# A change to a kernel

A Trainium2 kernel in raw Bass. Each change is traced through the code before it is run; then its result is given, and at the end why.

## The inputs

From the reference program:

~~~python
kernel_name = 'mk_adaln_ffn_d2_seqx_r4_7b47c7'
~~~

The reference program's inputs, by name, type and shape:

~~~text
x: float32 [16, 256, 256]
fside_16xSxS_0: float32 [16, 256, 256]
cond_64: float32 [16, 64]
mask_BxS_bk0: bool [16, 256]
L0_cond_g_in: float32 [256]
L0_cond_null_attn_bias: float32 [16]
L0_cond_Wq: float32 [256, 1024]
L0_cond_Wkv: float32 [256, 128]
L0_cond_Wo: float32 [1024, 256]
L0_cond_g_out: float32 [256]
L0_ffn_router_w: float32 [8, 256]
L0_ffn_W1: float32 [8, 256, 1024]
L0_ffn_b1: float32 [8, 1024]
L0_ffn_W2: float32 [8, 1024, 256]
L0_ffn_b2: float32 [8, 256]
L1_cond_wt: float32 [8, 256]
L1_cond_wg: float32 [8, 64]
L1_cond_w_gate: float32 [8, 256, 128]
L1_cond_w_up: float32 [8, 256, 128]
L1_cond_w_down: float32 [8, 128, 256]
L1_cond_sw_gate: float32 [256, 256]
L1_cond_sw_up: float32 [256, 256]
L1_cond_sw_down: float32 [256, 256]
L1_ffn_gate_w: float32 [8, 256]
L1_ffn_gate_b: float32 [8]
L1_ffn_expert_w: float32 [8, 256, 256]
L1_ffn_expert_b: float32 [8, 256]
~~~

## The kernel

This version passes the check below. Parts that the changes do not touch are left out, as marked.

~~~python
import numpy as np
def kernel_body(
    nc, x, side, cond_t, null_kv, mask, g_in, null_bias, wq, wkv, wo, router_t,
    w1, b1, w2, b2, wt_t, wg_t, moe_gate, moe_up, moe_down, sw_gate, sw_up, sw_down,
    gate_w_t, gate_b, expert_w_t, expert_b, g_out, out,
):
    from contextlib import ExitStack
    import concourse.bass as bass
    from concourse import mybir
    F32 = mybir.dt.float32
    BF16 = mybir.dt.bfloat16
    F16 = mybir.dt.float16
# ... lines 13 to 17 left out
    P = 128
    B, S, D = 16, 256, 256
    KD = D // P
# ... lines 21 to 23 left out
    H, DH = 16, 64
    INNER = H * DH
    NPAIR = H // 2
# ... lines 27 to 30 left out
    QL = S // 4
    KEY0 = S - QL
    LW = QL + 1
    NTW = B // 2
# ... lines 35 to 38 left out
    TILES_L = (B * QL + E0 + E0 * (P - 1)) // P
# ... lines 40 to 51 left out
    with ctx:
        def sb(name, shape, dt=F32):
            return ctx.enter_context(nc.sbuf_tensor(name, shape, dt))
        def sem(name):
            return ctx.enter_context(nc.semaphore(name))
        psum = ctx.enter_context(nc.psum_tensor("psum", [P, 8, 512], F32))
        bank = [psum[:, k, :] for k in range(8)]
# ... lines 59 to 64 left out
            def take(self, *shape, rows=P):
                n = int(np.prod(shape))
                ap = self.base[0:rows, self.at:self.at + n]
                self.at += n
                assert self.at <= self.base.shape[1], self.at
                if len(shape) == 2:
                    ap = ap.rearrange("p (a b) -> p a b", b=shape[1])
                if len(shape) == 3:
                    ap = ap.rearrange("p (a b c) -> p a b c", b=shape[1], c=shape[2])
                return ap
        ident = sb("ident", [P, P])
        ones = sb("ones", [P, P])
        before = sb("before", [P, P])
# ... lines 78 to 96 left out
        A = Arena(arena)
        wq_s = A.take(KD, INNER)
        wkv_r = A.take(KD, 2 * DH)
        wk_s = A.take(KD, P)
        wv_s = A.take(KD, DH)
        wo_s = A.take(NPAIR, D)
# ... lines 103 to 106 left out
        L = Arena(arena)
        L.at = A.at
# ... lines 109 to 111 left out
        q_t = A.take(NPAIR, S)
        k_t = A.take(1 + S)
        v_s = A.take(NB, DH)
        v_last = A.take(NB, DH)
        null_v = A.take(DH)
# ... lines 117 to 122 left out
        p_last = A.take(NB, 2, NPAIR)
        nmax = A.take(NSIM, 2)
        psum_row = A.take(NPR, 2)
        rinv = A.take(NPR, 2)
        at_t = A.take(NPAIR, S)
        mask_u8 = A.take(B * S // 4, rows=1).bitcast(U8)
        bias_l = L.take(NPAIR, LW)
        x_l = L.take(NTW, D)
        o_l = L.take(NTW + 1, D)
        h_l = L.take(NTW + 1, D)
        xn_l = L.take(D)
# ... lines 134 to 140 stand in the diff
        at_l = L.take(NPAIR, P)
        at_null = L.take(P)
        nm_l = [L.take(NPAIR) for _ in range(2)]
        rs_l = [L.take(NPAIR) for _ in range(2)]
        st_l = L.take(NTW + 1, 6)
        mv_l = L.take(NTW + 1, 2)
        rstd_l = L.take(NTW + 1)
        ht_l = tokens[:, 0:NTW + 1, :]
        pen_u8 = L.take(B * QL // 4).bitcast(U8)
        pen_l = L.take(B, QL)
        bias_p = [L.take(NPAIR, LW) for _ in range(2)]
# ... lines 152 to 189 left out
        slot = sb("slot", [P, NC])
# ... lines 191 to 260 left out
        assert E0 * NF * D + Z.at >= L.at
# ... lines 262 to 356 left out
        both = Q.take(E1, NC)
# ... lines 358 to 381 left out
        h_late = nc.dram_tensor("h_late", [1 + B * QL, D], F32, kind="Internal").ap()
# ... lines 383 to 389 left out
        ld_bias = sem("ld_bias")
# ... lines 391 to 406 left out
        x_ps = sem("x_ps")
        x_ev = sem("x_ev")
        k_ps = sem("k_ps")
        k_ev = sem("k_ev")
        q_ps = sem("q_ps")
        q_ev = sem("q_ev")
        v_ps = sem("v_ps")
        v_ev = sem("v_ev")
# ... lines 415 to 512 left out
        l_sub, l_e, l_p, l_t, l_tc, l_pv = simmed, exped, normed, turned, pt_ev, pv
        l_ac, l_oc, l_ht, l_htc, l_lg, late_qk = at_ev, o_ev, h_ps, h_ev, lg_ps, scores
# ... lines 515 to 555 left out
        def _(sp):
# ... lines 557 to 574 left out
            for t in range(2):
                sp.dma_start(x_l[t * QL:(t + 1) * QL, :, :], late_x[t, KEY0:S, :, :]).then_inc(ld_x[0], 16)
            for dst, src in (
                (gin[:, :], g_in), (wkv_r, wkv.rearrange("(k p) n -> p k n", p=P)),
                (wq_s, wq.rearrange("(k p) n -> p k n", p=P)), (nb_bc[:, :], null_bias.partition_broadcast(P)),
                (nk_col[0:DH, :], null_kv[0:1, :].rearrange("a d -> d a")),
                (nk_col[DH:P, :], null_kv[0:1, :].rearrange("a d -> d a")),
                (nv_col[0:DH, :], null_kv[1:2, :].rearrange("a d -> d a")),
                (nv_col[DH:P, :], null_kv[1:2, :].rearrange("a d -> d a")),
# ... lines 584 to 587 left out
            with sp.If(general):
# ... lines 589 to 594 left out
                sp.dma_start(null_v[0:1, :], null_kv[1:2, :]).then_inc(ld_bias, 16)
                sp.dma_start(bias[:, :, 1:W0], side[:, 0:P, 0:P].rearrange("h q k -> q h k")).then_inc(ld_bias, 16)
                sp.dma_start(bias[:, :, W0 + 1:SW], side[:, P:S, :].rearrange("h q k -> q h k")).then_inc(ld_bias, 16)
                sp.dma_start(wo_s, wo.rearrange("(j p) n -> p j n", p=P)).then_inc(ld_wo, 16)
                sp.dma_start(big_w[:, :], w1).then_inc(ld_w1, 16)
                sp.wait_ge(o_ps, B)
                sp.dma_start(w2_s, w2.rearrange("p (e k d) -> p e k d", e=E0, k=NF)).then_inc(ld_w2, 16)
                with sp.Fori(0, NC // 4) as r:
                    for u in range(4):
                        sp.wait_ge(hnorm, 4 * r + u + 1)
                        sp.dma_start(h_dram[bass.ds((4 * r + u) * P, P), :], h_n[u]).then_inc(h_st[u], 16)
                load_x()
            with sp.Else():
                for t in range(2):
# ... lines 609 to 615 stand in the diff
                sp.dma_start(big_w[:, :], w1).then_inc(ld_w1, 16)
                sp.wait_ge(hnorm, NTW + 1)
                sp.dma_start(h_late[0:1, :], h_l[0:1, NTW, :]).then_inc(l_hs, 16)
                sp.dma_start(h_late[1:, :].rearrange("(c p) d -> p c d", p=P), h_l[:, 0:NTW, :]).then_inc(l_hs, 16)
                sp.wait_ge(l_ht, (NTW + 2) // 2)
                sp.wait_ge(l_hs, 32)
                sp.dma_start(w2_s, w2.rearrange("p (e k d) -> p e k d", e=E0, k=NF)).then_inc(ld_w2, 16)
                sp.wait_ge(l_lg, 1)
                load_x()
            sp.wait_ge(table, 1)
            sp.wait_ge(got[0], 16)
# ... lines 627 to 634 left out
            def store_tiles(tiles, rows, late):
# ... lines 636 to 639 left out
                with sp.Fori(0, E0 // 2 if late else (tiles - 1) // 2) as r:
# ... lines 641 to 661 left out
            for k in range(KD):
                for half, src in enumerate((moe_gate, moe_up)):
# ... lines 664 to 674 left out
            with sp.Fori(0, TILES2 // RT) as r:
# ... lines 676 to 688 left out
            with sp.If(more_gates(sp)):
                with sp.Fori(0, B) as b:
# ... lines 691 to 696 left out
        def _(pool):
            pool.memset(ident[:, :], 0.0).then_inc(const, 1)
# ... lines 699 to 706 left out
            pool.affine_select(out=ident[:, :], in_=ident[:, :], compare_op=ALU.not_equal, fill=1.0, base=0,
# ... lines 708 to 724 left out
            with pool.If(general):
# ... lines 726 to 730 left out
                pool.memset(e_first[0:1, 0:1], 1.0).then_inc(gconst, 1)
                pool.memset(slot[:, :], 1.0).then_inc(slots, 1)
                pool.iota(token_i[:, :], [[P, NC]], base=0, channel_multiplier=1).then_inc(slots, 1)
                pool.memset(reserved[:, :], 0.0).then_inc(slots, 2)
                pool.wait_ge(ld_bias, 48)
                for c0 in (1, W0 + 1 + P):
                    pool.affine_select(out=bias[:, :, c0:c0 + P], in_=bias[:, :, c0:c0 + P], compare_op=ALU.is_ge, fill=-BIG,
                                       base=0, pattern=[[0, H], [-1, P]], channel_multiplier=1).then_inc(gconst, 1)
                pool.wait_ge(gsetup, NGSETUP)
                pool.sem_inc(gconst, 1)
                with pool.Fori(0, B) as b:
# ... lines 742 to 748 stand in the diff
                        pool.wait_ge(gconst, 1)
                    rows = bias_l[t * QL:(t + 1) * QL, :, 0:QL]
                    pool.affine_select(out=rows, in_=rows, compare_op=ALU.is_ge, fill=-BIG, base=0,
                                       pattern=[[0, NPAIR], [-1, QL]], channel_multiplier=1).then_inc(gconst, 1)
                pool.wait_ge(gconst, 2)
                pool.iota(token_i[:, 0:NTW], [[P, NTW]], base=1, channel_multiplier=1).then_inc(slots, 1)
                pool.wait_ge(slots, 1)
                for t in range(2):
                    pool.iota(seq_i[t * QL:(t + 1) * QL, :], [[2 * KEY0, NTW]], base=(t + 1) * KEY0, channel_multiplier=0).then_inc(slots, 1)
                pool.wait_ge(slots, 3)
                pool.iota(row_i[:, :], [[KEY0, B]], base=-CAPACITY, channel_multiplier=1).then_inc(slots, 1)
                pool.wait_ge(gsetup, 5)
                for t in range(2):
                    pool.tensor_copy(bias_p[t][:, :, QL], bias_l[:, :, QL]).then_inc(slots, 1)
                pool.wait_ge(slots, 6)
                def masked_bias(c, first):
                    for t in range(2):
                        if not first:
                            hold(pool, l_sub, 2 * c - 1 + t)
                        pool.tensor_tensor(bias_p[t][:, :, 0:QL], bias_l[:, :, 0:QL],
                                           pen_l[:, bass.ds(2 * c + t, 1), :].broadcast_to([P, NPAIR, QL]), ALU.add).then_inc(l_bp, 1)
                masked_bias(0, True)
                with pool.Fori(1, NTW) as c:
# ... lines 772 to 798 left out
            def expert_rows(rows, first):
                for i in range(first, NC):
                    c = UNIT_CHUNKS[i]
                    if i >= first + NU:
                        pool.wait_ge(a_x1, i - NU + 1)
                    gather_rows(yg[i % NU], rows, pos_i[:, c:c + 1], a_got[i % NU // 4])
                    if first:
# ... lines 806 to 812 left out
            with pool.Fori(SH_X // 2, SH_T // 2) as r:
# ... lines 814 to 840 left out
        def _(pe):
            pe.sem_inc(g_ps, 2)
            b_s, b_t, b_pv, b_a, b_b = bank[0:2], bank[2:4], bank[4:6], bank[6], bank[7]
            def project_x(b, first):
                pe.wait_ge(xnorm, b + 1)
                if not first:
                    pe.wait_ge(o_ev, b)
                for k in range(KD):
                    for n in range(NB):
                        mm = pe.transpose(b_a[:, k * S + n * P:k * S + (n + 1) * P], xn[:, n, k * P:(k + 1) * P], ident[:, :])
                mm.then_inc(x_ps, 1)
                pe.wait_ge(x_ev, b + 1)
                if not first:
                    pe.wait_ge(v_ev, b)
                for k in range(KD):
                    mm = pe.matmul(b_b[:, 0:S], wk_s[:, k, :], xn_t[:, k, 1:1 + S], start=k == 0, stop=k == KD - 1)
                mm.then_inc(k_ps, 1)
                for j in range(4):
                    bk = (b_a, b_b)[j % 2]
                    if j == 1:
                        pe.wait_ge(k_ev, b + 1)
                    if j >= 2:
                        pe.wait_ge(q_ev, 4 * b + j - 1)
                    for i in range(2):
                        for k in range(KD):
                            c = (2 * j + i) * P
                            mm = pe.matmul(bk[:, i * S:(i + 1) * S], wq_s[:, k, c:c + P], xn_t[:, k, 1:1 + S],
                                           start=k == 0, stop=k == KD - 1)
                    mm.then_inc(q_ps, 1)
            def project_v(b):
                pe.wait_ge(q_ev, 4 * b + 4)
                for n in range(NB):
                    o = b_b[:, S + n * DH:S + (n + 1) * DH]
# ... lines 874 to 877 left out
                for n in range(NB):
                    o = b_b[96:P, S + P + n * DH:S + P + (n + 1) * DH]
# ... lines 880 to 882 left out
            def qk(b, s):
                g, bk = b * H + s, b_s[s % 2]
                half = slice(DH * (s % 2), DH * (s % 2) + DH)
                if s == 0:
                    pe.wait_ge(q_ev, 4 * b + 4)
                    pe.wait_ge(k_ev, b + 1)
# ... lines 889 to 895 left out
            def turn(b, s):
# ... lines 897 to 899 left out
                for n, c0 in enumerate((0, W0, W0 + P)):
                    mm = pe.transpose(bk[:, n * P:(n + 1) * P], pn[:, s % NPN, c0:c0 + P], ident[:, :])
                mm.then_inc(turned, 1)
            def weigh(b, s):
                g, j = b * H + s, s // 2
                pe.wait_ge(pt_ev, g + 1 + T_FREE)
                if s == 0:
                    pe.wait_ge(v_ev, b + 1)
                if s % 4 == 0:
                    pe.wait_ge(at_ev, 4 * b + s // 4 + 1)
                o = b_pv[(s // 4) % 2][DH * (s % 2):DH * (s % 2) + DH, (j % 2) * S:(j % 2) * S + S]
                pe.matmul(o, v_s[:, 0, :], p_t[:, s % NPT, 0:S], start=True, stop=False)
                pe.matmul(o[:, P:S], v_s[:, 1, :], p_t[:, s % NPT, S:S + P], start=False, stop=True).then_inc(pv, 1)
            def last_keys(b):
                pe.wait_ge(normed, (b + 1) * H + NPR)
                pe.wait_ge(pt_ev, (b + 1) * H - 1 + T_FREE)
                for n in range(NB):
                    for hf in range(2):
                        mm = pe.matmul(b_t[0][DH * hf:DH * hf + DH, n * NPAIR:(n + 1) * NPAIR], v_last[96:P, n, :],
                                       p_last[96:P, n, hf, :], start=True, stop=True)
                mm.then_inc(last_ps, 1)
            def project_o(b):
                pe.wait_ge(at_done, b + 1)
                for n in range(NB):
                    for j in range(NPAIR):
                        mm = pe.matmul(b_a[:, n * D:(n + 1) * D], at_t[:, j, n * P:(n + 1) * P], wo_s[:, j, :],
                                       start=j == 0, stop=j == NPAIR - 1)
# ... lines 927 to 945 left out
            def turn_late_x(c):
                pe.wait_ge(xnorm, c + 1)
                for k in range(KD):
                    mm = pe.transpose(bank[7][:, k * P:(k + 1) * P], xn_l[:, k * P:(k + 1) * P], ident[:, :])
                mm.then_inc(x_ps, 1)
            def project_late_kv(c):
                pe.wait_ge(x_ev, c + 1)
                for k in range(KD):
                    pe.matmul(bank[7][:, 2 * P:3 * P], wk_s[:, k, :], xt_l[:, k, :], start=k == 0, stop=k == KD - 1)
                for t in range(2):
                    for k in range(KD):
# ... lines 957 to 969 stand in the diff
                        half, m, to = slice(u * DH, (u + 1) * DH), j // 2, slice(j % 2 * QL, (j % 2 + 1) * QL)
                        mm = pe.matmul(bank[2 * t + u][to, m * LW:(m + 1) * LW], q_l[half, j, t * QL:(t + 1) * QL],
                                       k_l[half, t, :], start=True, stop=True)
# ... lines 973 to 1018 stand in the diff
                for c in range(NC):
                    if c % (NC // 2) == 0:
                        pe.wait_ge(cpart, 2 * r + 1 + c // (NC // 2))
                    mm = pe.matmul(bank[6][:, 0:w], one_b, cmp_s[:, c * w:(c + 1) * w], start=c == 0, stop=c == NC - 1)
                mm.then_inc(csum, 1)
            def search_and_table():
                with pe.Fori(0, NSTEP // 3) as r:
                    for u in range(3):
                        count(3 * r + u)
                pe.wait_ge(cpart, 2 * NSTEP + 1)
                pe.matmul(bank[6][:, 0:E0], ones[:, :], part, start=True, stop=True).then_inc(csum, 1)
                for n, what in enumerate((tie, above)):
# ... lines 1031 to 1040 left out
            def late_rank_and_table():
                pe.wait_ge(l_in, 1)
                for c in range(NTW):
                    mm = pe.transpose(bank[c // 4][:, c % 4 * P:(c % 4 + 1) * P], key_l[:, c:c + 1].broadcast_to([P, P]), ident[:, :])
# ... lines 1045 to 1047 left out
                for t in range(2):
                    mm = pe.matmul(bank[2 + t][:, 0:NTW], ones[t * QL:(t + 1) * QL, :], like_null[t * QL:(t + 1) * QL, :], start=True, stop=True)
# ... lines 1050 to 1067 left out
            def rows_in(i, u, turn_no):
                hold(pe, got[u], 16 * turn_no + 16)
                pe.wait_ge(g_ev, i)
                for k in range(KD):
                    mm = pe.transpose(bank[0][:, k * P:(k + 1) * P], gath[u][:, k * P:(k + 1) * P], ident[:, :])
# ... lines 1073 to 1082 left out
            def turn_up(j, u):
# ... lines 1084 to 1086 left out
                for f in range(NF):
                    mm = pe.transpose(bank[3 + f // 4][:, (f % 4) * P:(f % 4 + 1) * P], act1[u][:, f * P:(f + 1) * P], ident[:, :])
# ... lines 1089 to 1097 left out
            def experts(tiles):
# ... lines 1099 to 1108 left out
                with pe.Fori(0, (tiles - 1) // 2) as r:
# ... lines 1110 to 1119 left out
            with pe.If(general):
# ... lines 1121 to 1130 left out
                with pe.Fori(0, B - 1) as b:
# ... lines 1132 to 1134 left out
                with pe.Fori(0, NC // 4) as r:
                    for half in range(2):
                        for u in (2 * half, 2 * half + 1):
# ... lines 1138 to 1140 left out
                            for k in range(KD):
                                mm = pe.transpose(bank[u % 2][:, k * P:(k + 1) * P], h_n[u][:, k * P:(k + 1) * P], ident[:, :])
                            mm.then_inc(h_ps, 1)
                        for u in (2 * half, 2 * half + 1):
                            c = 4 * r + u
                            pe.wait_ge(h_ev, c + 1 + 2)
                            for k in range(KD):
                                mm = pe.matmul(bank[7][:, bass.ds(c * E0, E0)], h_t[u % 2][:, k, :], router_g[:, k, 0:E0],
                                               start=k == 0, stop=k == KD - 1)
                            mm.then_inc(lg_ps, 1)
                search_and_table()
                experts(TILES)
            with pe.Else():
                pe.wait_ge(setup, NSETUP)
# ... lines 1155 to 1169 stand in the diff
                for c in range(NTW + 1):
                    pe.wait_ge(hnorm, c + 1)
                    if c == 0:
                        pe.wait_ge(l_oc, NTW + 1)
                    for k in range(KD):
                        mm = pe.transpose(bank[c // 2][:, (c % 2 * KD + k) * P:(c % 2 * KD + k + 1) * P], h_l[:, c, k * P:(k + 1) * P],
                                          ident[:, :])
                    if c % 2 or c == NTW:
                        mm.then_inc(l_ht, 1)
                for g in range(NTW // 2):
                    pe.wait_ge(l_htc, g + 1)
# ... lines 1181 to 1188 left out
                for n in range(2):
                    mm = pe.transpose(bank[5][:, n * P:(n + 1) * P], lgt_s[:, n * P:(n + 1) * P], ident[:, :])
# ... lines 1191 to 1193 left out
            def turn_x1(v):
# ... lines 1195 to 1197 left out
                for k in range(KD):
                    for n, c in enumerate(unit(v)[1]):
                        mm = pe.transpose(bank[3 * (v % 2)][:, k * S + n * P:k * S + (n + 1) * P], x2[:, c, k * P:(k + 1) * P], ident[:, :])
# ... lines 1201 to 1209 left out
            def shared_up(b, q, first):
                if not first:
                    pe.wait_ge(a_lk, 3 * (2 * b - 1 + q))
                for half, w in enumerate((sg_s, su_s)):
# ... lines 1214 to 1273 left out
            def choice_in(i, u, turn_no):
# ... lines 1275 to 1277 left out
                for k in range(KD):
                    mm = pe.transpose(bank[0][:, k * P:(k + 1) * P], c_gath[u][:, k * P:(k + 1) * P], ident[:, :])
# ... lines 1280 to 1288 left out
            def choice_turn(i, u):
# ... lines 1290 to 1292 left out
                pe.transpose(bank[1][:, 0:M1], c_mid[u], ident[:, :]).then_inc(c_mt, 1)
# ... lines 1294 to 1315 left out
            with pe.Fori(1, TILES2 // GT) as r:
# ... lines 1317 to 1322 left out
            def turn_z(b, u):
# ... lines 1324 to 1326 left out
                for k in range(KD):
                    for n in range(NB):
                        mm = pe.transpose(bank[0][:, k * S + n * P:k * S + (n + 1) * P], z_s[u][:, n, k * P:(k + 1) * P], ident[:, :])
# ... lines 1330 to 1377 left out
            with pe.Fori(1, B // RT) as r:
# ... lines 1379 to 1382 left out
            def every_expert(b, first):
                pe.wait_ge(d_back, 16 * b + 16)
                for e in range(E2):
                    if not first or e >= 2:
# ... lines 1387 to 1393 left out
            with pe.If(more_gates(pe)):
                every_expert(0, True)
                with pe.Fori(1, B) as b:
                    every_expert(b, False)
        @block.scalar
        def _(act):
            act.sem_inc(t_eva, 1)
            b_a, b_b = bank[6], bank[7]
            def copies(b):
                act.wait_ge(x_ps, b + 1)
                act.copy(xn_t[:, :, 1:1 + S], b_a.rearrange("p (k t) -> p k t", k=KD)).then_inc(x_ev, 1)
                act.wait_ge(k_ps, b + 1)
                act.copy(k_t[:, 1:1 + S], b_b[:, 0:S]).then_inc(k_ev, 1)
                for j in range(4):
                    act.wait_ge(q_ps, 4 * b + j + 1)
                    act.copy(q_t[:, 2 * j:2 * j + 2, :], (b_a, b_b)[j % 2].rearrange("p (a t) -> p a t", a=2)).then_inc(q_ev, 1)
            def attend(b, more):
                for s in range(H):
                    g = b * H + s
                    act.wait_ge(normed, g + 1)
                    act.wait_ge(simmed, g + 1 + S_FREE)
                    for n, (c0, c1) in enumerate(((0, W0), (W0, SW))):
                        a = act.activation(pr[:, s % NPR, c0:c1], sim[:, s % NSIM, c0:c1], ACT.Exp,
                                           bias=nmax[:, s % NSIM, n:n + 1], scale=-1.0,
                                           accum_out=psum_row[:, s % NPR, n:n + 1])
                    a.then_inc(exped, 1)
                if more:
# ... lines 1421 to 1453 stand in the diff
            with act.If(general):
                act.sem_inc(exped, NSIM)
                act.sem_inc(o_ev, 1)
                act.sem_inc(h_ev, 2)
                act.wait_ge(xvar, 1)
                act.activation(rstd[:, :], xmv[:, :, 1], ACT.Sqrt, bias=eps_col[:, 0:1]).then_inc(xsd, 1)
                act.wait_ge(setup, NSETUP)
                copies(0)
                with act.Fori(0, B - 1) as b:
                    attend(b, True)
                attend(B - 1, False)
                act.wait_ge(ovar, 1)
                act.activation(r_rstd, omv[:, :, 1], ACT.Sqrt, bias=eps_col[:, 0:1]).then_inc(osd, 1)
                with act.Fori(0, NC // 4) as r:
                    for u in range(4):
                        c = 4 * r + u
                        act.wait_ge(lg_ps, c + 1)
                        act.wait_ge(h_ps, c + 1 + 4)
                        act.copy(h_t[u % 2], bank[u % 2][:, 0:D].rearrange("p (k t) -> p k t", k=KD)).then_inc(h_ev, 1)
                act.wait_ge(lsub, 1)
                act.activation(ex, ex, ACT.Exp).then_inc(lexp, 1)
# ... lines 1475 to 1487 stand in the diff
                act.copy(o_l[:, NTW, :], bank[1][:, 0:D]).then_inc(l_oc, 1)
                act.wait_ge(o_ps, NTW + 1)
                act.copy(o_l[:, NTW - 1, :], bank[0][:, 0:D]).then_inc(l_oc, 1)
                act.wait_ge(ovar, 1)
                act.activation(rstd_l, mv_l[:, :, 1], ACT.Sqrt, bias=eps_col[:, 0:1]).then_inc(osd, 1)
                act.activation(act_warm[:, :], eps_col[:, :], ACT.Exp)
                act.copy(iota_l, iota_f[:, :].unsqueeze(2).broadcast_to([P, P, NTW])).then_inc(l_rep, 1)
                for m in range((NTW + 2) // 2):
                    n = min(2, NTW + 1 - 2 * m)
                    act.wait_ge(l_ht, m + 1)
                    act.copy(ht_l[:, 2 * m:2 * m + n, :], bank[m][:, 0:n * D].rearrange("p (c d) -> p c d", c=n)).then_inc(l_htc, 1)
                act.wait_ge(lt_ps, 1)
                act.copy(lgt_s, bank[6][:, 0:2 * P]).then_inc(lt_ev, 1)
                act.wait_ge(lsub, 1)
                act.activation(lex_l, lex_l, ACT.Exp).then_inc(lexp, 1)
            act.wait_ge(ld_b, 32)
            act.wait_ge(table, 1)
            def up_copy(i, u):
                act.wait_ge(up_ps, i + 1)
                act.copy(act1[u].rearrange("p (a f) -> p a f", a=2), psum[:, 1:3, :]).then_inc(up_ev, 1)
# ... lines 1508 to 1514 left out
            def experts(tiles):
                up_copy(0, 0)
                with act.Fori(0, (tiles - 1) // 2) as r:
# ... lines 1518 to 1528 left out
            def copy_x1(v):
                act.wait_ge(a_t, v + 1)
                act.copy(p_s[:, unit(v)[0], :], bank[3 * (v % 2)].rearrange("p (k t) -> p k t", k=KD)).then_inc(a_tc, 1)
            def copy_shared(b):
                act.wait_ge(a_d, b + 1)
                act.copy(p_s[:, unit(b)[0], :], bank[6].rearrange("p (n d) -> p n d", n=NB)).then_inc(a_dc, 1)
            def copy_up(b, q):
# ... lines 1536 to 1541 left out
                act.copy(gu[q][:, S:], up[:, S:]).then_inc(a_lk, 1)
# ... lines 1543 to 1560 left out
            act.copy(iota_rep, iota_f[:, :].unsqueeze(2).broadcast_to([P, P, NTC])).then_inc(rep_ok, 1)
            act.wait_ge(lsub, 2)
            act.activation(gex, gex, ACT.Exp, scale=0.5).then_inc(lexp, 1)
# ... lines 1564 to 1566 left out
            def choice_step(i, u, turn_no):
                static = isinstance(i, int)
                if not static or i < TILES2:
                    act.wait_ge(c_g, i + 1)
                    act.copy(c_gt[u], bank[0][:, 0:D].rearrange("p (k t) -> p k t", k=KD)).then_inc(c_gc, 1)
                if not static or 4 <= i:
# ... lines 1573 to 1576 left out
                    act.copy(c_y[w], bank[5][:, 0:D]).then_inc(c_yc, 1)
                if not static or 1 <= i < TILES2 + 1:
                    v = (u - 1) % RT
                    act.wait_ge(c_up, i)
                    act.copy(c_leak[v], bank[2 + v][:, 0:M1]).then_inc(c_lk, 1)
            for i in range(3 * RT):
                choice_step(i, i % RT, i // RT)
            with act.Fori(3, TILES2 // RT) as r:
# ... lines 1585 to 1595 left out
            def gates(b, u):
                act.wait_ge(d_sub, b + 1)
                act.activation(fdiff[u], ftop[u][:, 1:2], ACT.Tanh, bias=ftop[u][:, 0:1], scale=-1.0)
                act.copy(flogs[:, bass.ds(b, 1), :].rearrange("p a e -> p (a e)"), flog[u]).then_inc(d_exp, 1)
# ... lines 1600 to 1618 left out
            with act.Fori(1, B // RT) as r:
# ... lines 1620 to 1623 left out
            def every_expert(b, first):
                for e in range(E2):
                    act.wait_ge(d_e, 2 * B + E2 * b + e + 1)
                    if not first or e >= 2:
                        act.wait_ge(f_r, E2 * b + e - 1)
                    act.activation(ge[e % 2].rearrange("p n d -> p (n d)"), bank[2 + e % 2], ACT.Gelu).then_inc(d_ge, 1)
            with act.If(more_gates(act)):
                act.wait_ge(d_ch, 11)
                act.activation(flower, flower, ACT.Exp, scale=2.0).then_inc(d_exp, 1)
                every_expert(0, True)
                with act.Fori(1, B) as b:
                    every_expert(b, False)
        @block.vector
        def _(dve):
# ... lines 1638 to 1645 left out
            def scale_weights():
# ... lines 1647 to 1650 left out
                for k in range(KD):
                    dve.tensor_scalar(wq_s[:, k, :], wq_s[:, k, :], gin[:, k:k + 1], DH ** -0.5, ALU.mult, ALU.mult).then_inc(setup, 1)
                    for half in range(2):
                        dve.tensor_scalar(wk_s[:, k, half * DH:(half + 1) * DH], wkv_r[:, k, 0:DH], gin[:, k:k + 1], None,
                                          ALU.mult)
                    dve.tensor_scalar(wv_s[:, k, :], wkv_r[:, k, DH:], gin[:, k:k + 1], None, ALU.mult).then_inc(setup, 1)
                    dve.tensor_scalar(router_g[:, k, 0:E0], router[:, k, :], gout[:, k:k + 1], None, ALU.mult).then_inc(setup, 1)
            def general_setup():
# ... lines 1659 to 1668 left out
                dve.wait_ge(ld_bias, 48)
# ... lines 1670 to 1679 left out
            def normalise_x(b, first):
                if not first:
                    dve.wait_ge(x_ps, b)
# ... lines 1683 to 1687 left out
            def copy_v(b):
                dve.wait_ge(v_ps, b + 1)
                dve.tensor_copy(v_last[96:P, :, :], b_b[96:P, S + P:2 * S].rearrange("p (n d) -> p n d", n=NB))
                dve.tensor_copy(v_s[:, :, :], b_b[:, S:S + P].rearrange("p (n d) -> p n d", n=NB)).then_inc(v_ev, 1)
            def biased(b, s):
# ... lines 1693 to 1695 left out
                for n, (c0, c1) in enumerate(((0, W0), (W0, SW))):
# ... lines 1697 to 1712 left out
            def attend(b, more):
# ... lines 1714 to 1722 left out
                        normalise_x(b + 1, False)
                invert(b, H - 1)
                copy_pt(b, H - 2)
                copy_pt(b, H - 1)
                copy_at(b, 3)
                dve.wait_ge(last_ps, b + 2)
                dve.wait_ge(at_ev, 4 * b + 4 + PV_FREE)
                dve.tensor_tensor(at_t[:, :, P - 1:S:P], at_t[:, :, P - 1:S:P],
                                  b_t[0][:, 0:NB * NPAIR].rearrange("p (n j) -> p j n", n=NB), ALU.add).then_inc(at_done, 1)
                if more:
                    copy_v(b + 1)
# ... lines 1734 to 1742 stand in the diff
                    at[0] += 1
                    ins.then_inc(gch0, 1)
                    hold(dve, gch0, LDV0 + LDV * c + at[0])
                def biased_late(t):
                    hold(dve, late_qk, 2 * c + t + 1)
                    hold(dve, l_bp, 2 * c + t + 1)
                    llink(dve.tensor_tensor(sim_l[t].rearrange("p (a j) w -> p a j w", a=2),
                                            psum[:, 2 * t:2 * t + 2, 0:4 * LW].rearrange("p a (j w) -> p a j w", w=LW),
                                            bias_p[t].rearrange("p (a j) w -> p a j w", a=2), ALU.add))
                    llink(dve.tensor_reduce(nm_l[t], sim_l[t], AXX, ALU.max))
                    dve.tensor_tensor(sim_l[t], sim_l[t], nm_l[t].unsqueeze(2).broadcast_to([P, NPAIR, LW]),
                                      ALU.subtract).then_inc(l_sub, 1)
                def probs(t):
                    hold(dve, l_e, 2 * c + t + 1)
                    llink(dve.tensor_reduce(rs_l[t], ex_l[t], AXX, ALU.add))
                    llink(dve.reciprocal(rs_l[t], rs_l[t]))
                    dve.tensor_tensor(ex_l[t], ex_l[t], rs_l[t].unsqueeze(2).broadcast_to([P, NPAIR, LW]),
                                      ALU.mult).then_inc(l_p, 1)
                if not last:
                    hold(dve, x_ps, c + 1)
                    normalise_late(c + 1)
# ... lines 1764 to 1776 stand in the diff
            def late_attention():
                dve.wait_ge(ld_x[0], 32)
                for c in range(NTW):
                    st = dve.bn_stats(st_l[:, c, :], x_l[:, c, :])
                st.then_inc(gch0, 1)
                dve.wait_ge(gch0, 1)
                for c in range(NTW):
                    st = dve.bn_aggr(mv_l[:, c, :], st_l[:, c, :])
                st.then_inc(xvar, 1)
                scale_weights()
                for t in range(2):
                    dve.tensor_copy(bias_l[t * DH:(t + 1) * DH, :, QL].rearrange("p (u m) -> p u m", u=2),
                                    nb_bc[t * DH:(t + 1) * DH, :].rearrange("p (m t u) -> p t u m", t=2, u=2)[:, t, :, :]).then_inc(gsetup, 1)
                dve.tensor_copy(k_l[:, :, QL], nk_col[:, 0:1].broadcast_to([P, 2])).then_inc(gsetup, 1)
                dve.tensor_scalar(at_null, ones[:, :], nv_col[:, 0:1], None, ALU.mult).then_inc(gsetup, 1)
                dve.wait_ge(l_pen, 16)
                dve.tensor_scalar(pen_l, pen_u8.rearrange("p (b k) -> p b k", b=B), BIG, -BIG, ALU.mult, ALU.add).then_inc(gsetup, 1)
                dve.wait_ge(xsd, 1)
# ... lines 1795 to 1801 stand in the diff
                with dve.Fori(1, NTW - 1) as c:
                    attend_late(c, False, False)
                attend_late(NTW - 1, False, True)
                end = LDV0 + LDV * NTW
                for k, c in enumerate((NTW, NTW - 1)):
                    dve.wait_ge(l_oc, NTW + k)
                    st = dve.bn_stats(st_l[:, c, :], o_l[:, c, :])
                st.then_inc(gch0, 1)
                dve.wait_ge(gch0, end + 1)
                for c in range(NTW + 1):
                    st = dve.bn_aggr(mv_l[:, c, :], st_l[:, c, :])
# ... lines 1813 to 1827 left out
            def general_routing():
# ... lines 1829 to 1846 left out
                def search():
# ... lines 1848 to 1868 left out
                    with dve.Fori(0, NSTEP // 3) as r:
# ... lines 1870 to 1895 left out
                link(dve.tensor_tensor(above, fin, slot[:, :].unsqueeze(1).broadcast_to(bt), ALU.mult))
                dve.sem_inc(tie_in, 1)
                link(dve.tensor_tensor(token_s[:, :], token_i[:, :], slot[:, :], ALU.mult))
# ... lines 1899 to 1908 left out
                link(dve.scalar_tensor_tensor(rank, rank, reserved[:, 0:1], slot[:, :].unsqueeze(1).broadcast_to(bt), ALU.add, ALU.mult))
# ... lines 1910 to 1925 left out
                def fill_table(blocks):
                    for m, cols in enumerate(blocks):
# ... lines 1928 to 1944 left out
            def late_routing():
                b9, b8 = [P, NTW + 1, E0], [P, NTW, E0]
                rows = psum[:, 0:2, :].rearrange("p a f -> p (a f)")
# ... lines 1948 to 2045 left out
                for t in range(2):
                    dve.tensor_copy(odd[P - QL:P, :, t], pos_l[t * QL:(t + 1) * QL, :])
# ... lines 2048 to 2061 left out
                link(dve.tensor_scalar(odd[0:QL, :, :], in_odd[0:QL, :].rearrange("p (c t) -> p c t", t=2), float(P), None, ALU.mult))
# ... lines 2063 to 2092 left out
            def experts(tiles, late):
                scale_rows(0)
                dve.wait_ge(ld_b, 32)
                with dve.Fori(0, E0 // 2 if late else (tiles - 1) // 2) as r:
# ... lines 2097 to 2117 left out
            with dve.If(general):
# ... lines 2119 to 2124 left out
                with dve.Fori(0, B - 1) as b:
# ... lines 2126 to 2139 left out
                with dve.Fori(0, NC // 4) as r:
# ... lines 2141 to 2166 left out
            def add_rows(i, first):
                c = UNIT_CHUNKS[i]
                if i % 4 == 0:
                    dve.wait_ge(a_got[i % NU // 4], 64 * ((i - first) // NU + 1))
                dve.tensor_tensor(x2[:, c, :], x2[:, c, :], yg[i % NU], ALU.add).then_inc(a_x1, 1)
            def rows_and_products(first):
                for b in range(SH_X):
                    shared_products(dve, b, b % 2)
                    for i in range(NU + 4 * b, NU + 4 * b + 4):
                        add_rows(i, first)
# ... lines 2177 to 2215 left out
            for k, m in enumerate((m1, m2)):
# ... lines 2217 to 2228 left out
            for k, oh_k in enumerate((oh1, oh2)):
# ... lines 2230 to 2281 left out
            with dve.Fori(2, TILES2 // RT) as r:
# ... lines 2283 to 2328 left out
            def gated_step(b, u, turn_no):
# ... lines 2330 to 2333 left out
                for first, then, times in ((chain, sums, 3), (sums, chain, 1), (outs, outs, 2), (sums, sums, 1)):
                    for _ in range(times):
                        next(first, None)
# ... lines 2337 to 2366 left out
            with dve.Fori(1, B // RT) as r:
# ... lines 2368 to 2373 left out
            def every_expert(b, first):
                for e in range(E2):
                    hold(dve, d_ge, 2 * B + E2 * b + e + 1)
                    if e == 0 and not first:
# ... lines 2378 to 2386 left out
            with dve.If(more_gates(dve)):
# ... lines 2388 to 2398 left out
                with dve.Fori(1, B) as b:
                    every_expert(b, False)
def kernel(**inputs):
# ... lines 2402 to 2407 left out
    laid = {
# ... lines 2409 to 2411 left out
        "null_kv": i["cond_64"][0:2],
# ... lines 2413 to 2440 left out
~~~

## The check

Each version is built for the chip and then run in the instruction-level simulator with its race detector on. The run must end, and the outputs must be finite and agree with the reference within bounds. A version can fail by a data race, a semaphore race, a deadlock, NaN or inf, wrong values, a read of memory that it has not written, or a refusal by the build. The simulator fills memory that was never written with NaN and refuses most reads of bytes that still belong to an earlier tile.

## Change 1, to the kernel above

~~~diff
--- before.py
+++ after.py
@@ -134,7 +134,7 @@
         xt_l = L.take(KD, P)
         q_l = L.take(NPAIR, P)
         k_l = L.take(2, LW)
-        v_l = L.take(2, DH)
+        v_l = L.take(4, DH)
         sim_l = [L.take(NPAIR, LW) for _ in range(2)]
         ex_l = [L.take(NPAIR, LW) for _ in range(2)]
         pt_l = [L.take(NPAIR * P) for _ in range(2)]
@@ -609,7 +609,8 @@
                     rows = slice(t * QL, (t + 1) * QL)
                     for u in range(2):
                         sp.dma_start(bias_l[rows, u * NPAIR // 2:(u + 1) * NPAIR // 2, 0:QL], late_side[t, u, KEY0:S, :, KEY0:S]).then_inc(ld_bias, 16)
-                    sp.dma_start(v_l[QL:LW, t, :], null_kv[1:2, :]).then_inc(ld_bias, 16)
+                    for u in range(2):
+                        sp.dma_start(v_l[QL:LW, 2 * t + u, :], null_kv[1:2, :]).then_inc(ld_bias, 16)
                 sp.dma_start(pen_u8.rearrange("p (b k) -> p b k", b=B),
                              mask.rearrange("a (b s) -> (a b) s", s=S)[:, KEY0:S].partition_broadcast(P)).then_inc(l_pen, 16)
                 sp.dma_start(wo_s, wo.rearrange("(j p) n -> p j n", p=P)).then_inc(ld_wo, 16)
@@ -742,7 +743,7 @@
                     for s in range(H):
                         norm_head(b, s)
             with pool.Else():
-                pool.wait_ge(ld_bias, 96)
+                pool.wait_ge(ld_bias, 128)
                 pool.wait_ge(const, NCONST)
                 for t in range(2):
                     if t:
@@ -957,13 +958,15 @@
                         mm = pe.matmul(bank[7][0:QL, 3 * P + t * DH:3 * P + (t + 1) * DH], xt_l[:, k, t * QL:(t + 1) * QL],
                                        wv_s[:, k, :], start=k == 0, stop=k == KD - 1)
                 mm.then_inc(k_ps, 1)
-            def project_late_q(c):
-                for j in range(NPAIR):
-                    for k in range(KD):
-                        mm = pe.matmul(bank[j // 4][:, (j % 4) * P:(j % 4 + 1) * P], wq_s[:, k, j * P:(j + 1) * P], xt_l[:, k, :],
-                                       start=k == 0, stop=k == KD - 1)
-                    if j % 4 == 3:
-                        mm.then_inc(q_ps, 1)
+            def project_late_q(c, first):
+                for a in (1, 0):
+                    if a == 0 and not first:
+                        pe.wait_ge(l_oc, c - 1)
+                    for j in range(4 * a, 4 * a + 4):
+                        for k in range(KD):
+                            mm = pe.matmul(bank[a][:, (j % 4) * P:(j % 4 + 1) * P], wq_s[:, k, j * P:(j + 1) * P], xt_l[:, k, :],
+                                           start=k == 0, stop=k == KD - 1)
+                    mm.then_inc(q_ps, 1)
             def late_scores(c, t):
                 for j in range(NPAIR):
                     for u in range(2):
@@ -973,46 +976,44 @@
                 mm.then_inc(late_qk, 1)
             def turn_late(t):
                 for j in range(NPAIR):
-                    mm = pe.transpose(bank[4 + j // 4][0:LW, (j % 4) * P:(j % 4 + 1) * P], ex_l[t][:, j, :], ident[:, :])
+                    mm = pe.transpose(bank[4 - 2 * t + j // 4][0:LW, (j % 4) * P:(j % 4 + 1) * P], ex_l[t][:, j, :], ident[:, :])
                 mm.then_inc(l_t, 1)
-            def weigh_late(t):
+            def weigh_late(slot, t):
+                v = v_l[0:LW, 2 * t + slot, :]
                 for u in range(2):
-                    mm = pe.matmul(bank[6][u * DH:(u + 1) * DH, :].rearrange("p (j q) -> p j q", q=QL), v_l[0:LW, t, :],
+                    mm = pe.matmul(bank[6][u * DH:(u + 1) * DH, :].rearrange("p (j q) -> p j q", q=QL), v,
                                    pt_l[t][0:LW, u * NPAIR * QL:(u + 1) * NPAIR * QL].rearrange("p (j q) -> p j q", q=QL), start=True, stop=True)
                 mm.then_inc(l_pv, 1)
             def project_late_o(bk, lhs):
                 for j in range(NPAIR):
                     mm = pe.matmul(bk[:, 0:D], lhs(j), wo_s[:, j, :], start=j == 0, stop=j == NPAIR - 1)
                 mm.then_inc(o_ps, 1)
-            def attend_late(c, first, last):
+            def attend_late(c, slot, first, last):
                 hold(pe, q_ev, 2 * c + 2)
                 hold(pe, k_ev, c + 1)
                 late_scores(c, 0)
+                if not last:
+                    turn_late_x(c + 1)
                 if not first:
                     pe.wait_ge(l_tc, 2 * c)
                     pe.wait_ge(l_ac, 2 * c - 1)
-                    weigh_late(1)
+                    weigh_late(1 - slot, 1)
                 late_scores(c, 1)
+                pe.wait_ge(v_ev, c + 1)
                 if not last:
-                    pe.wait_ge(v_ev, c + 1)
-                    turn_late_x(c + 1)
+                    project_late_kv(c + 1)
                 pe.wait_ge(l_sub, 2 * c + 1)
                 if not first:
                     pe.wait_ge(l_ac, 2 * c)
                     project_late_o(bank[0], lambda j: at_l[:, j, :])
                 if not last:
-                    project_late_kv(c + 1)
+                    project_late_q(c + 1, first)
                 pe.wait_ge(l_p, 2 * c + 1)
                 turn_late(0)
-                pe.wait_ge(l_tc, 2 * c + 1)
-                pe.wait_ge(v_ev, c + 1)
-                weigh_late(0)
-                if not last:
-                    if not first:
-                        pe.wait_ge(l_oc, c)
-                    project_late_q(c + 1)
                 pe.wait_ge(l_p, 2 * c + 2)
                 turn_late(1)
+                pe.wait_ge(l_tc, 2 * c + 1)
+                weigh_late(slot, 0)
             cols = E0 * NC
             def count(r):
                 w = NCAND * E0
@@ -1155,15 +1156,16 @@
                 pe.wait_ge(gsetup, 5)
                 turn_late_x(0)
                 project_late_kv(0)
-                project_late_q(0)
-                attend_late(0, True, False)
+                project_late_q(0, True)
+                attend_late(0, 0, True, False)
                 pe.wait_ge(ld_wo, 16)
-                with pe.Fori(1, NTW - 1) as c:
-                    attend_late(c, False, False)
-                attend_late(NTW - 1, False, True)
+                with pe.Fori(0, (NTW - 2) // 2) as r:
+                    for u in range(2):
+                        attend_late(2 * r + u + 1, (u + 1) % 2, False, False)
+                attend_late(NTW - 1, (NTW - 1) % 2, False, True)
                 pe.wait_ge(l_tc, 2 * NTW)
                 pe.wait_ge(l_ac, 2 * NTW - 1)
-                weigh_late(1)
+                weigh_late((NTW - 1) % 2, 1)
                 project_late_o(bank[1], lambda j: at_null)
                 pe.wait_ge(l_ac, 2 * NTW)
                 project_late_o(bank[0], lambda j: at_l[:, j, :])
@@ -1421,33 +1423,37 @@
                     copies(b + 1)
                 hold(act, o_ps, b + 1)
                 act.copy(tokens[:, bass.ds(b * NB, NB), :], b_a.rearrange("p (n d) -> p n d", n=NB)).then_inc(o_ev, 1)
-            def attend_late(c, first, last):
+            def late_rows(c):
+                act.wait_ge(x_ps, c + 1)
+                act.copy(xt_l, bank[7][:, 0:D].rearrange("p (k t) -> p k t", k=KD)).then_inc(x_ev, 1)
+            def late_keys_and_values(c, slot):
+                act.wait_ge(k_ps, c + 1)
+                act.copy(k_l[:, :, 0:QL], bank[7][:, 2 * P:3 * P].rearrange("p (t s) -> p t s", t=2)).then_inc(k_ev, 1)
+                act.copy(v_l[0:QL, slot::2, :], bank[7][0:QL, 3 * P:4 * P].rearrange("p (t d) -> p t d", t=2)).then_inc(v_ev, 1)
+            def attend_late(c, slot, first, last):
+                if not last:
+                    late_rows(c + 1)
                 if not first:
                     act.wait_ge(l_pv, 2 * c)
                     act.copy(at_l[:, :, QL:P], bank[6].rearrange("p (j q) -> p j q", q=QL)).then_inc(l_ac, 1)
-                act.wait_ge(k_ev, c + 1)
-                act.copy(v_l[0:QL, :, :], bank[7][0:QL, 3 * P:4 * P].rearrange("p (t d) -> p t d", t=2)).then_inc(v_ev, 1)
-                act.wait_ge(l_sub, 2 * c + 1)
-                act.activation(ex_l[0], sim_l[0], ACT.Exp).then_inc(l_e, 1)
                 if not last:
-                    act.wait_ge(x_ps, c + 2)
-                    act.copy(xt_l, bank[7][:, 0:D].rearrange("p (k t) -> p k t", k=KD)).then_inc(x_ev, 1)
-                act.wait_ge(l_sub, 2 * c + 2)
-                act.activation(ex_l[1], sim_l[1], ACT.Exp).then_inc(l_e, 1)
+                    late_keys_and_values(c + 1, 1 - slot)
+                for t in range(2):
+                    act.wait_ge(l_sub, 2 * c + 1 + t)
+                    act.activation(ex_l[t], sim_l[t], ACT.Exp).then_inc(l_e, 1)
                 if not first:
                     act.wait_ge(o_ps, c)
                     act.copy(o_l[:, bass.ds(c - 1, 1), :].rearrange("p a d -> p (a d)"), bank[0][:, 0:D]).then_inc(l_oc, 1)
-                act.wait_ge(l_t, 2 * c + 1)
-                act.copy(pt_l[0][0:LW, :].rearrange("p (a t) -> p a t", a=2), psum[0:LW, 4:6, :]).then_inc(l_tc, 1)
+                if not last:
+                    late_queries(c + 1)
+                for t in range(2):
+                    act.wait_ge(l_t, 2 * c + 1 + t)
+                    act.copy(pt_l[t][0:LW, :].rearrange("p (a t) -> p a t", a=2), psum[0:LW, 4 - 2 * t:6 - 2 * t, :]).then_inc(l_tc, 1)
                 act.wait_ge(l_pv, 2 * c + 1)
                 act.copy(at_l[:, :, 0:QL], bank[6].rearrange("p (j q) -> p j q", q=QL)).then_inc(l_ac, 1)
-                if not last:
-                    late_queries(c + 1)
-                act.wait_ge(l_t, 2 * c + 2)
-                act.copy(pt_l[1][0:LW, :].rearrange("p (a t) -> p a t", a=2), psum[0:LW, 4:6, :]).then_inc(l_tc, 1)
             def late_queries(c):
-                for a in range(2):
-                    act.wait_ge(q_ps, 2 * c + a + 1)
+                for n, a in enumerate((1, 0)):
+                    act.wait_ge(q_ps, 2 * c + n + 1)
                     act.copy(q_l[:, 4 * a:4 * a + 4, :], bank[a].rearrange("p (j t) -> p j t", j=4)).then_inc(q_ev, 1)
             act.wait_ge(const, NCONST)
             general = branch(act)
@@ -1475,13 +1481,14 @@
             with act.Else():
                 act.wait_ge(xvar, 1)
                 act.activation(rstd_l[:, 0:NTW], mv_l[:, 0:NTW, 1], ACT.Sqrt, bias=eps_col[:, 0:1]).then_inc(xsd, 1)
-                act.wait_ge(x_ps, 1)
-                act.copy(xt_l, bank[7][:, 0:D].rearrange("p (k t) -> p k t", k=KD)).then_inc(x_ev, 1)
+                late_rows(0)
+                late_keys_and_values(0, 0)
                 late_queries(0)
-                attend_late(0, True, False)
-                with act.Fori(1, NTW - 1) as c:
-                    attend_late(c, False, False)
-                attend_late(NTW - 1, False, True)
+                attend_late(0, 0, True, False)
+                with act.Fori(0, (NTW - 2) // 2) as r:
+                    for u in range(2):
+                        attend_late(2 * r + u + 1, (u + 1) % 2, False, False)
+                attend_late(NTW - 1, (NTW - 1) % 2, False, True)
                 act.wait_ge(l_pv, 2 * NTW)
                 act.copy(at_l[:, :, QL:P], bank[6].rearrange("p (j q) -> p j q", q=QL)).then_inc(l_ac, 1)
                 act.wait_ge(o_ps, NTW)
@@ -1734,9 +1741,6 @@
             def normalise_late(c):
                 row = x_l[:, bass.ds(c, 1), :].rearrange("p a d -> p (a d)")
                 dve.tensor_scalar(xn_l, row, mv_l[:, bass.ds(c, 1), 0], rstd_l[:, bass.ds(c, 1)], ALU.subtract, ALU.mult).then_inc(xnorm, 1)
-            def late_keys(c):
-                dve.wait_ge(k_ps, c + 1)
-                dve.tensor_copy(k_l[:, :, 0:QL], bank[7][:, 2 * P:3 * P].rearrange("p (t s) -> p t s", t=2)).then_inc(k_ev, 1)
             def attend_late(c, first, last):
                 at = [0]
                 def llink(ins):
@@ -1764,13 +1768,11 @@
                 biased_late(0)
                 biased_late(1)
                 probs(0)
+                probs(1)
                 if not first:
                     hold(dve, l_oc, c)
                     dve.bn_stats(st_l[:, bass.ds(c - 1, 1), :].rearrange("p a s -> p (a s)"),
                                  o_l[:, bass.ds(c - 1, 1), :].rearrange("p a d -> p (a d)"))
-                probs(1)
-                if not last:
-                    late_keys(c + 1)
                 assert at[0] == LDV
             LDV = 8
             LDV0 = 2
@@ -1795,7 +1797,6 @@
                 dve.reciprocal(rstd_l[:, 0:NTW], rstd_l[:, 0:NTW]).then_inc(gch0, 1)
                 dve.wait_ge(gch0, 2)
                 normalise_late(0)
-                late_keys(0)
                 dve.wait_ge(gconst, 2)
                 dve.wait_ge(gsetup, 5)
                 attend_late(0, True, False)
~~~

### Trace

1. Hunks in order.
- H1: `v_l` grows from (2, DH) to (4, DH), 128 words (512 B) more in arena `L`.
- H2: SP loads the null value row into 4 slots of `v_l`; `ld_bias` gets two more DMAs.
- H3: Pool waits `ld_bias` 128 instead of 96.
- H4: `project_late_q(c, first)` fills bank 1, then bank 0, with a wait `l_oc >= c - 1` before bank 0.
- H5: `turn_late(1)` writes banks 2-3; `weigh_late` takes a `v_l` slot; PE `attend_late` is reordered; the PE wait `l_oc >= c` goes.
- H6: PE loop unrolled by two, slot = c % 2.
- H7: ACT gains `late_rows` and `late_keys_and_values` (`xt_l`, `k_l`, `v_l`, bank 7); reordered; `late_queries` copies bank 1 first.
- H8: ACT prologue and loop match H6.
- H9-H11: DVE `late_keys` removed, `probs(1)` moved before `bn_stats`.

2. `ld_bias`: per t, 2 bias DMAs and 2 null DMAs, so 2 × 4 × 16 = 128, which equals the Pool wait. PE reads row QL of `v_l` after `l_tc`, which follows `l_p`, and DVE waits `gconst` 2, posted by Pool after `ld_bias` 128. Closed. The arena total cannot be formed from the printed lines.

3. Slots. `slot::2` gives indices slot and 2 + slot, which equals `2 * t + slot`. With NTW = 8 the loop runs r = 0..2, c = 1..6, slot = (u + 1) % 2 = c % 2; the tail has c = 7, slot 1. ACT trip c writes `v_l` slot (c+1) % 2, last read by `weigh_late(1 - slot, 1)` in PE trip c. ACT waits `l_pv >= 2c` first. `l_pv` counts: trip 0 posts 1, trip 1 posts 2 and 3, so 2c is that matmul. Closed.

4. Bank 0, `project_late_o` against `project_late_q`. `l_oc` reaches c in ACT trip c. PE trip c calls `project_late_q(c + 1, first)`, so the wait is `l_oc >= c`. Trip 1: `l_oc >= 1`, posted after `o_ps >= 1`, which PE has issued just before. ACT reaches that copy after `l_sub >= 4`, which needs `late_scores(1, 1)`, already issued. No cycle. In the prologue and trip 0 `first` is true and no projection of o precedes. Bank 1 is rewritten after `l_sub >= 2c + 1`, which follows DVE's read of banks 0-1. Closed.

5. Banks 2-3. `turn_late(1)` follows `l_p >= 2c + 2`, after DVE's read of banks 2-3. `late_scores(c + 1, 1)` follows `l_tc >= 2c + 2`, ACT's copy out of them. Banks 4-5 in `turn_late(0)` of trip c+1 sit behind the same wait. Bank 6: `weigh_late(slot, 0)` overwrites what ACT copies as `l_ac` 2c, waited on earlier in the trip when not first. Closed.

6. `xn_l`. PE trip c `turn_late_x(c + 1)` waits `xnorm >= c + 2`; DVE posts it at the top of trip c after `x_ps >= c + 1`. Trip 0: `x_ps` 1 comes from the prologue. No cycle.

7. Bank 7, with `turn_late_x(c + 1)` now ahead of `pe.wait_ge(v_ev, c + 1)`. The transposes write `bank[7][:, 0:256]`. ACT reads `bank[7][:, 256:384]` (posts `k_ev`) and then `bank[7][0:QL, 384:512]` (posts `v_ev`). Is the second copy finished when PE writes bank 7? PE holds `q_ev >= 2c + 2` at the top. ACT issues `late_keys_and_values(c)` before `late_queries(c)`, both in the prologue and in trip c−1, with waits in between. The Trainium skill, page "PSUM — Partial Sum Buffer", states that the ScalarE queue is strict FIFO and that an increment attached to an engine instruction fires on its completion. The q copies that post `q_ev` come two or more instructions after the v copy. This rests on ACT order and not on a direct wait; it is a read followed by another engine's write, and it is taken as closed, with some residual doubt.

8. `xt_l`. ACT `late_rows(c + 1)` overwrites `xt_l`, read by `project_late_q(c)` and `project_late_kv(c)`. ACT has waited `q_ps >= 2c + 2` in `late_queries(c)`, posted by the last of those matmuls. Closed.

9. `k_l`. ACT writes `k_l[:, :, 0:QL]` after `k_ps >= c + 2`. That increment is on the last matmul of `project_late_kv(c + 1)`, issued after `late_scores(c, 1)`, the last reader. The Trainium skill, page "TensorE: Matmul & The Clock Gate", states that matmuls start and end in program order. Column QL is written by DVE in setup, different bytes of SBUF. `late_scores(c, 0)` holds `k_ev >= c + 1`. Closed. `project_late_kv(c + 1)` writes bank 7 after `x_ev >= c + 2`, and ACT reads it again only after `k_ps`.

10. `q_l`. ACT `late_queries(c + 1)` follows `q_ps`, posted after both `late_scores(c, ·)`. The first `q_ps` belongs to bank 1, and ACT copies bank 1 with n = 0; PE writes bank 0 meanwhile, another bank. ACT's copy of o out of bank 0 may overlap PE writes to bank 1 only.

11. `sim_l` and `ex_l`. DVE `biased_late(t)` of trip c+1 overwrites `sim_l[t]` after `probs(t)` held `l_e`. ACT's Exp into `ex_l[t]` in trip c+1 comes after its wait `l_t >= 2c + 1 + t`, so the transposes have read it. `pt_l[0]` is rewritten in trip c+1 after `l_pv >= 2c + 1`; `pt_l[1]` after `l_pv >= 2c + 2` at the top of trip c+1.

12. `at_l`. ACT's write of `[QL:P]` in trip c must follow `project_late_o` of trip c−1: it waited `o_ps >= c - 1` in trip c−1. The write of `[0:QL]` follows `o_ps >= c`. PE reads after `l_ac >= 2c`, which counts both halves.

13. Deadlock walk, trip 1. PE scores 0, turn x(2); ACT `late_rows(2)`; PE `l_tc >= 2` and `l_ac >= 1` come from ACT trip 0; weigh, scores 1, `v_ev >= 2` from ACT trip 0; kv(2); ACT at copy, keys, Exps, o copy; PE q(2); ACT queries; DVE `probs(0)`, `probs(1)`; PE turns; ACT copies; weigh. Every wait is fed. Trip 7 skips the "not last" parts on all engines, and the tail needs `l_tc` 16, `l_ac` 15, `l_pv` 16, all reached.

14. Tail banks. `project_late_o(bank[1], ...)` follows `l_sub >= 15`. The later `h_l` transposes into banks 0-4 follow `l_oc >= 9`, after ACT's copies of banks 2-5. In DVE, `llink` count stays 8. `bn_stats` now follows the `l_p` multiply on other bytes, and the next instruction holds a semaphore; what it writes in `st_l` is read only after the closing `gch0` wait.

15. Weighing. No count disagrees and no cycle appears. The riskiest new access is `turn_late_x(c + 1)` writing bank 7 before the `v_ev` wait; `hold(pe, q_ev, 2 * c + 2)` closes it through ACT's order. The arena growth is small. The forecast is a pass, with a race report on bank 7 as the main alternative.

Verdict before the run: it passes the check (chance of passing: 77 in 100).

### Result

The version passed the check. It also gave the right result on a Trainium2 chip.

## Why change 1 passed

A near version failed with a data race:

~~~text
PsumBankConflict: PSUM bank conflict (core 0): Activation READ(psum) and the earlier DVE READ(psum) both use PSUM bank 7, partitions 0-31, and nothing orders them: the earlier instruction is DVE instruction #38 and engine Activation is only synchronized with DVE instructions through #37.
Prior Instruction I-9079 : DVE TensorCopy wait:S[k_ps]>=1 out=[dt.float32@arena_set+13448:[[23216, 128], [65, 2], [1, 64]]] in=[dt.float32@psum_set+3840:[[4096, 128], [1, 128]]]  update:S[k_ev]++1
Current Instruction I-6670 : ACT TensorCopy wait:S[k_ps]>=1 out=[dt.float32@arena_set+13578:[[23216, 64], [128, 2], [1, 64]]] in=[dt.float32@psum_set+3968:[[4096, 64], [1, 128]]]  update:S[v_ev]++1
~~~

From that version to this one (the hunks that bear on the fault; 2 others are left out):

~~~diff
--- before.py
+++ after.py
@@ -1427,6 +1427,7 @@
                 act.wait_ge(x_ps, c + 1)
                 act.copy(xt_l, bank[7][:, 0:D].rearrange("p (k t) -> p k t", k=KD)).then_inc(x_ev, 1)
-            def late_values(c, slot):
+            def late_keys_and_values(c, slot):
                 act.wait_ge(k_ps, c + 1)
+                act.copy(k_l[:, :, 0:QL], bank[7][:, 2 * P:3 * P].rearrange("p (t s) -> p t s", t=2)).then_inc(k_ev, 1)
                 act.copy(v_l[0:QL, slot::2, :], bank[7][0:QL, 3 * P:4 * P].rearrange("p (t d) -> p t d", t=2)).then_inc(v_ev, 1)
             def attend_late(c, slot, first, last):
@@ -1741,7 +1742,4 @@
                 row = x_l[:, bass.ds(c, 1), :].rearrange("p a d -> p (a d)")
                 dve.tensor_scalar(xn_l, row, mv_l[:, bass.ds(c, 1), 0], rstd_l[:, bass.ds(c, 1)], ALU.subtract, ALU.mult).then_inc(xnorm, 1)
-            def late_keys(c):
-                dve.wait_ge(k_ps, c + 1)
-                dve.tensor_copy(k_l[:, :, 0:QL], bank[7][:, 2 * P:3 * P].rearrange("p (t s) -> p t s", t=2)).then_inc(k_ev, 1)
             def attend_late(c, first, last):
                 at = [0]
@@ -1772,6 +1770,4 @@
                 probs(0)
                 probs(1)
-                if not last:
-                    late_keys(c + 1)
                 if not first:
                     hold(dve, l_oc, c)
@@ -1802,5 +1798,4 @@
                 dve.wait_ge(gch0, 2)
                 normalise_late(0)
-                late_keys(0)
                 dve.wait_ge(gconst, 2)
                 dve.wait_ge(gsetup, 5)
~~~

The weak spot is PSUM bank 7, which holds the new keys in columns 256:384 and the values in 384:512. The kernel before the change read it from two engines in turn: DVE copied the keys, and ACT's value copy sat behind `act.wait_ge(k_ev, c + 1)`. The change drops that wait. It stays right because `late_keys_and_values` now does both copies on ACT after `act.wait_ge(k_ps, c + 1)`, and DVE's `late_keys` is gone, so these results have one reader.

The near version kept `late_keys` on DVE while `late_values` on ACT waited only on `k_ps`. Its message names that pair: I-9079 (DVE, offset 3840 = 7 × 512 + 256, posts `k_ev`) and I-6670 (ACT, offset 3968 = 7 × 512 + 384, posts `v_ev`). Both wait on `k_ps>=1` and nothing orders them.

The rule comes from the Trainium skill, page "PSUM — Partial Sum Buffer": two engines on one bank and 32-partition quadrant at once collide, even when both read and the columns are disjoint. The message agrees. That page reports a hardware error and wrong data for such pairs; no run of the near version on a chip is shown here.

The trace in hindsight. Steps 7 and 9 decided it by tracing bank 7 with ACT as the reader. The trace never listed the removed `act.wait_ge(k_ev, c + 1)` nor asked whether two engines read bank 7, which is the risk the near version shows.

Step 10 is false in "may overlap PE writes to bank 1 only": trip 7 has no `project_late_q` and no `l_oc` wait, so the copy can overlap `turn_late` writes to banks 4-5 and 2-3. None is bank 0.

Step 7 inferred completion order from queue order; the race detector accepted `hold(pe, q_ev, 2 * c + 2)` there. Step 2 could not form the arena total; the build accepted it.

To carry over. When PSUM copies are moved between engines or a wait before one is removed, list every engine that reads each bank and quadrant after the same matmul semaphore. Two different engines need an order between them even for reads of disjoint columns.
